# A change to a kernel

A Trainium2 kernel in Tile. Each change is traced through the code before it is run; then its result is given, and at the end why.

## The inputs

From the reference program:

~~~python
kernel_name = 'mk_decoder_preln_d1_seqx_r4_6cbac6'
~~~

The reference program's inputs, by name, type and shape:

~~~text
x: float32 [4, 512, 256]
ctx_1024: float32 [4, 1601, 256]
mask_BxSxS2_bk1: bool [4, 512, 1601]
L0_attn_W_in: float32 [1024, 256]
L0_attn_W_conv: float32 [512, 1, 4]
L0_attn_b_conv: float32 [512]
L0_attn_W_x: float32 [32, 512]
L0_attn_W_dt: float32 [512, 512]
L0_attn_b_dt: float32 [512]
L0_attn_W_out: float32 [256, 512]
L0_attn_A_log: float32 [512, 16]
L0_attn_D: float32 [512]
L0_xattn_Wq: float32 [256, 256]
L0_xattn_bq: float32 [256]
L0_xattn_Wk: float32 [256, 256]
L0_xattn_bk: float32 [256]
L0_xattn_Wv: float32 [256, 256]
L0_xattn_bv: float32 [256]
L0_xattn_Wo: float32 [256, 256]
L0_xattn_bo: float32 [256]
L0_ffn_Wg: float32 [8, 256]
L0_ffn_W1: float32 [8, 704, 256]
L0_ffn_W2: float32 [8, 704, 256]
L0_ffn_W3: float32 [8, 256, 704]
~~~

## The kernel

This version passes the check below. Parts that the changes do not touch are left out, as marked.

~~~python
from contextlib import ExitStack
import concourse.bass as bass
import concourse.tile as tile
from concourse import mybir
from concourse.bass import IndirectOffsetOnAxis
F32 = mybir.dt.float32
FPR = mybir.dt.float32r
BF = mybir.dt.bfloat16
U8 = mybir.dt.uint8
I32 = mybir.dt.int32
U32 = mybir.dt.uint32
AF = mybir.ActivationFunctionType
ALU = mybir.AluOpType
AX = mybir.AxisListType
PSUM = bass.MemoryType.PSUM
DRAM = bass.MemoryType.DRAM
MULT, ADD, SUB, MAX, MIN = ALU.mult, ALU.add, ALU.subtract, ALU.max, ALU.min
NB, S, D, DI, NS = 4, 512, 256, 512, 16
CK, WIN = 1601, 512
NE, H = 8, 704
T = NB * S
CAP, NTL = 640, 5
XGR = 2048
ROW = D + 2
EPS = 1e-5
NEG = -1.0e9
C_BCONV, C_WCONV, C_ALOG, C_D, C_BDT, C_BQ, C_BK, C_BV, C_END = 0, 4, 20, 84, 88, 92, 94, 96, 98
def body(tc, x, ctx, mask, small, bo, winT, wdtT, wxB, woutT, wqT, wkT, wv, woT, wgT, w12, w3, out):
    nc = tc.nc
    V, G, A, P, SP = nc.vector, nc.gpsimd, nc.scalar, nc.tensor, nc.sync
    main = ExitStack()
    dp = main.enter_context(tc.tile_pool(name="dram", bufs=1, space=DRAM))
    x2d = dp.tile([T, D], F32, name="x2d")
    xg = dp.tile([NE * XGR, ROW], F32, name="xg")
    const = main.enter_context(tc.tile_pool(name="const", bufs=1))
    def ct(shape, dt, name):
        return const.tile(shape, dt, tag=name, name=name)
    ph = ExitStack()
    wts = ph.enter_context(tc.tile_pool(name="wts", bufs=1))
    sb = ph.enter_context(tc.tile_pool(name="sb", bufs=1))
    def wt(shape, name, dt=F32):
        return wts.tile(shape, dt, tag=name, name=name)
    A.preload_act_table_set("natural_log_exp_and_others")
    xt = {}
    def load_x(b):
        xt[b] = sb.tile([128, 4, D], F32, tag="xt", bufs=3, name=f"xt{b}")
        SP.dma_start(xt[b], x[b * S:(b + 1) * S, :].rearrange("(c p) d -> p c d", p=128))
    load_x(0)
    w_in = wt([128, 2, 1024], "w_in")
    for j in range(2):
        SP.dma_start(w_in[:, :, j * 512:(j + 1) * 512], winT[:, :, j * 512:(j + 1) * 512])
    sm = ct([128, C_END], F32, "sm")
    SP.dma_start(sm, small)
    w_dt = wt([128, 4, 512], "w_dt")
    SP.dma_start(w_dt, wdtT)
    w_xB = wt([128, 4, 16], "w_xB")
    SP.dma_start(w_xB, wxB)
    load_x(1)
    w_out = wt([128, 4, D], "w_out")
    SP.dma_start(w_out, woutT)
    w_q = ct([128, 2, D], F32, "w_q")
    SP.dma_start(w_q, wqT)
    w_k = ct([128, 2, D], F32, "w_k")
    SP.dma_start(w_k, wkT)
    w_g = ct([128, 2, NE], F32, "w_g")
    SP.dma_start(w_g, wgT)
    ident = ct([128, 128], F32, "ident")
    G.memset(ident, 1.0)
    G.affine_select(ident, ident, [[-1, 128]], ALU.is_equal, 0.0, base=0, channel_multiplier=1)
    half = ct([128, 4], F32, "half")
    G.memset(half, -0.5)
    negA = ct([128, 4, NS], F32, "negA")
    A.activation(negA.rearrange("p a b -> p (a b)"), sm[:, C_ALOG:C_ALOG + 64], AF.Exp)
    V.tensor_scalar(negA.rearrange("p a b -> p (a b)"), negA.rearrange("p a b -> p (a b)"), -1.0, None, MULT)
    flags = ct([128, 24], F32, "flags")
    G.memset(flags, 0.0)
    ones_bf = ct([128, 128], BF, "ones_bf")
    G.memset(ones_bf, 1.0)
    tri_bf = ct([128, 128], BF, "tri_bf")
    G.affine_select(tri_bf, ones_bf, [[1, 128]], ALU.is_gt, 0.0, base=0, channel_multiplier=-1)
    negi_bf = ct([128, 128], BF, "negi_bf")
    G.memset(negi_bf, NEG)
    G.affine_select(negi_bf, negi_bf, [[-1, 128]], ALU.is_equal, 0.0, base=0, channel_multiplier=1)
    iota8 = ct([128, 8], F32, "iota8")
    G.iota(iota8, [[1, 8]], base=0, channel_multiplier=0, allow_small_or_imprecise_dtypes=True)
    base8 = ct([128, 8], F32, "base8")
    G.iota(base8, [[XGR, 8]], base=0, channel_multiplier=0, allow_small_or_imprecise_dtypes=True)
    tokid = ct([128, 16], I32, "tokid")
    G.iota(tokid, [[128, 16]], base=0, channel_multiplier=1)
    kc1 = ct([128, 13], F32, "kc1")
    G.iota(kc1, [[-128, 13]], base=2048, channel_multiplier=-1, allow_small_or_imprecise_dtypes=True)
    kc2 = ct([128, 13], F32, "kc2")
    G.iota(kc2, [[128, 13]], base=1, channel_multiplier=1, allow_small_or_imprecise_dtypes=True)
    macc = ct([128, NE], BF, "macc")
    G.memset(macc, 0.0)
    wvo = ct([128, 2, D], F32, "wvo")
    bob = ct([128, D], F32, "bob")
    def cp(eng, o, i):
        if eng == "a":
            A.activation(o, i, AF.Identity)
        elif eng == "v":
            V.tensor_copy(o, i)
        else:
            G.tensor_copy(o, i)
    psb = ph.enter_context(tc.tile_pool(name="psb", bufs=3, space=PSUM))
    psm = ph.enter_context(tc.tile_pool(name="psm", bufs=3, space=PSUM))
    pst = ph.enter_context(tc.tile_pool(name="pst", bufs=2, space=PSUM))
    def mm_ps(name):
        return psm.tile([128, 512], F32, tag="mm", name=name)
    def tp_ps(name):
        return pst.tile([128, 512], F32, tag="tp", name=name)
    fill = sb.tile([128, ROW], F32, tag="fill", name="fill")
    G.memset(fill, 0.0)
    G.iota(fill[:, D + 1:D + 2].bitcast(I32), [[0, 1]], base=T, channel_multiplier=1)
    for e in range(NE):
        for j in range(NTL):
            SP.dma_start(xg[e * XGR + j * 128:e * XGR + (j + 1) * 128, :], fill)
    SP.dma_start(out[T:T + 128, :], fill[:, 0:D])
    wvt = sb.tile([128, 2, D], F32, tag="fx", bufs=3, name="wvt")
    SP.dma_start(wvt, wv)
    wot = sb.tile([128, 2, D], F32, tag="fx", bufs=3, name="wot")
    SP.dma_start(wot, woT)
    bor = sb.tile([1, D], F32, tag="bor", name="bor")
    SP.dma_start(bor, bo)
    onesr = sb.tile([1, 128], F32, tag="onesr", name="onesr")
    G.memset(onesr, 1.0)
    def prep_w():
        ps = mm_ps("ps_wvo")
        for j in range(2):
            for c in range(2):
                P.matmul(ps[:, j * D:(j + 1) * D], wvt[:, c, j * 128:(j + 1) * 128], wot[:, c, :],
                         start=c == 0, stop=c == 1)
        cp("v", wvo.rearrange("p a b -> p (a b)"), ps)
        bvb = sb.tile([128, 2, 128], F32, tag="p", bufs=2, name="bvb")
        for c in range(2):
            V.tensor_copy(bvb[:, c, :], sm[:, C_BV + c:C_BV + c + 1].to_broadcast([128, 128]))
        ps = mm_ps("ps_bo")
        for c in range(2):
            P.matmul(ps[:, 0:D], bvb[:, c, :], wot[:, c, :], start=c == 0, stop=False)
        P.matmul(ps[:, 0:D], onesr, bor, start=False, stop=True)
        cp("v", bob, ps[:, 0:D])
    def rstd_of(var, n):
        t = sb.tile([128, n], F32, tag=f"rs{n}", bufs=3, name="rs")
        V.tensor_scalar(t, var, EPS, None, ADD)
        r = sb.tile([128, n], F32, tag=f"rr{n}", bufs=3, name="rr")
        G.tensor_tensor(r, t, half[:, 0:n], ALU.pow)
        return r
    def ln(dst, src):
        st = sb.tile([128, 6], F32, tag="st", bufs=3, name="st")
        V.bn_stats(st, src)
        mv = sb.tile([128, 2], F32, tag="mv", bufs=3, name="mv")
        V.bn_aggr(mv, st)
        r = rstd_of(mv[:, 1:2], 1)
        V.tensor_scalar(dst, src, mv[:, 0:1], r, SUB, MULT)
    st8 = {}
    def a_steps(b):
        L = []
        xn = {}
        def s_ln(tt):
            def f():
                xn[tt] = sb.tile([128, D], F32, tag="xn", bufs=4, name=f"xn{b}_{tt}")
                ln(xn[tt], xt[b][:, tt, :])
            return f
        def s_tp():
            d = st8.setdefault(b, {})
            d["xnT"] = sb.tile([128, 2, S], F32, tag="fx", bufs=3, name=f"xnT{b}")
            for c in range(2):
                ps = tp_ps(f"ps_xnT{b}{c}")
                for tt in range(4):
                    P.transpose(ps[:, tt * 128:(tt + 1) * 128], xn[tt][:, c * 128:(c + 1) * 128], ident)
                cp("a" if c else "v", d["xnT"][:, c, :], ps)
        def s_in(j):
            def f():
                d = st8[b]
                if j == 0:
                    d["xsr"] = sb.tile([128, 8, S], F32, tag="xsr", bufs=2, name=f"xsr{b}")
                ps = mm_ps(f"ps_in{b}{j}")
                for c in range(2):
                    P.matmul(ps, w_in[:, c, j * 128:(j + 1) * 128], d["xnT"][:, c, :], start=c == 0, stop=c == 1)
                o = d["xsr"][:, j, :]
                if j >= 4:
                    cp("a", o, ps)
                else:
                    w = C_WCONV + 4 * j
                    A.activation(o, ps, AF.Identity, bias=sm[:, C_BCONV + j:C_BCONV + j + 1], scale=sm[:, w + 3:w + 4])
                    for s in range(1, 4):
                        V.scalar_tensor_tensor(o[:, s:], ps[:, 0:S - s], sm[:, w + 3 - s:w + 4 - s], o[:, s:], MULT, ADD)
            return f
        def s_silu():
            d = st8[b]
            f = d["xsr"].rearrange("p a b -> p (a b)")
            A.activation(f, f, AF.Silu)
        def s_B():
            d = st8[b]
            d["B"] = sb.tile([128, 4, NS], F32, tag="B", bufs=2, name=f"B{b}")
            ps = tp_ps(f"ps_B{b}")
            for tt in range(4):
                for k in range(4):
                    P.matmul(ps[:, tt * NS:(tt + 1) * NS], d["xsr"][:, k, tt * 128:(tt + 1) * 128], w_xB[:, k, :],
                             start=k == 0, stop=k == 3)
            cp("v", d["B"].rearrange("p a b -> p (a b)"), ps[:, 0:64])
        def s_dt(j):
            def f():
                d = st8[b]
                if j == 0:
                    d["zb"] = sb.tile([128, 4, S], F32, tag="zb", bufs=1, name=f"zb{b}")
                    d["dt"] = sb.tile([128, 4, S], F32, tag="dt", bufs=2, name=f"dt{b}")
                ps = mm_ps(f"ps_dt{b}{j}")
                for k in range(4):
                    P.matmul(ps, w_dt[:, k, j * 128:(j + 1) * 128], d["xsr"][:, k, :], start=k == 0, stop=k == 3)
                V.tensor_scalar(d["zb"][:, j, :], ps, sm[:, C_BDT + j:C_BDT + j + 1], None, ADD)
            return f
        def s_sp(h):
            def f():
                d = st8[b]
                z = d["zb"][:, 2 * h:2 * h + 2, :].rearrange("p a b -> p (a b)")
                t = d["dt"][:, 2 * h:2 * h + 2, :].rearrange("p a b -> p (a b)")
                xs = d["xsr"][:, 2 * h:2 * h + 2, :].rearrange("p a b -> p (a b)")
                G.tensor_scalar(t, z, 40.0, -1e30, MIN, MAX)
                A.activation(t, t, AF.Exp)
                A.activation(t, t, AF.Ln, bias=1.0)
                V.tensor_tensor(t, t, z, MAX)
                V.tensor_tensor(z, t, xs, MULT)
            return f
        def s_uT(tt):
            def f():
                d = st8[b]
                if tt == 0:
                    d["uT"] = sb.tile([128, 4, DI], F32, tag="uT", bufs=2, name=f"uT{b}")
                ps = tp_ps(f"ps_uT{b}{tt}")
                for j in range(4):
                    P.transpose(ps[:, j * 128:(j + 1) * 128], d["zb"][:, j, tt * 128:(tt + 1) * 128], ident)
                cp("a" if tt % 2 else "v", d["uT"][:, tt, :], ps)
            return f
# ... lines 235 to 237 left out
    BENG = "aagaaga"
    cnt = [0]
    def s_n(b, n):
        d = st8[b]
        a = sb.tile([128, 4, S], F32, tag="a", bufs=2, name=f"a{b}_{n}")
# ... lines 243 to 245 left out
        for tt in range(4):
            t = sb.tile([128, DI], F32, tag="bt", bufs=5, name=f"bt{b}_{n}_{tt}")
# ... lines 248 to 257 left out
        for j in range(4):
            ps = psb.tile([128, 512], F32, tag="b", name=f"ps_b{b}_{n}_{j}")
# ... lines 260 to 265 left out
        else:
            if n == 1:
                d["S"] = sb.tile([128, 4, S], F32, tag="S", bufs=2, name=f"S{b}")
            s = d["S"].rearrange("p a b -> p (a b)")
            G.tensor_tensor(s, d["h0"] if n == 1 else s, f, ADD)
    def k_steps(b):
        L = []
        d = st8.setdefault(b, {})
        def s_cnt(qt):
            def f():
                m = sb.tile([128, 1664], BF, tag="mk", bufs=1, name=f"mk{b}{qt}")
                G.memset(m[:, CK:1664], 1.0)
                G.dma_start(m[:, 0:CK], mask[b * S + qt * 128:b * S + (qt + 1) * 128, :])
                if qt == 0:
                    d["cs"] = sb.tile([128, 13], F32, tag="cs", name=f"cs{b}")
                ps = tp_ps(f"ps_cnt{b}{qt}")
                for kc in range(13):
                    P.matmul(ps[:, kc:kc + 1], m[:, kc * 128:(kc + 1) * 128], ones_bf[:, 0:1], start=True, stop=True)
                if qt == 0:
                    V.tensor_copy(d["cs"], ps[:, 0:13])
                else:
                    V.tensor_tensor(d["cs"], ps[:, 0:13], d["cs"], ADD)
            return f
        def s_win():
            t = sb.tile([128, 2, 13], F32, tag="kt", name=f"kt{b}")
            V.scalar_tensor_tensor(t[:, 0, :], d["cs"], S - 0.5, kc1, ALU.is_lt, MULT)
            V.scalar_tensor_tensor(t[:, 1, :], d["cs"], S - 0.5, kc2, ALU.is_lt, MULT)
            m = sb.tile([128, 2], F32, tag="km", name=f"km{b}")
# ... lines 294 to 297 left out
            r = sb.tile([1, 4], F32, tag="kr", name=f"kr{b}")
# ... lines 299 to 303 left out
            ki = sb.tile([1, 1], I32, tag="ki", bufs=2, name=f"ki{b}")
# ... lines 305 to 307 left out
            d["cx"] = sb.tile([128, 4, D], F32, tag="fx", bufs=3, name=f"cx{b}")
            SP.dma_start(d["cx"], ctx[b, bass.ds(k0, WIN), :].rearrange("(c p) d -> p c d", p=128))
            d["mw"] = sb.tile([128, 4, WIN], BF, tag="mw", name=f"mw{b}")
            G.dma_start(d["mw"], mask[b * S:(b + 1) * S, bass.ds(k0, WIN)].rearrange("(c p) k -> p c k", p=128))
        def s_cT():
            d["cxT"] = sb.tile([128, 2, WIN], F32, tag="fx", bufs=3, name=f"cxT{b}")
            for c in range(2):
                ps = tp_ps(f"ps_cxT{b}{c}")
                for kc in range(4):
                    P.transpose(ps[:, kc * 128:(kc + 1) * 128], d["cx"][:, kc, c * 128:(c + 1) * 128], ident)
                cp("a" if c else "v", d["cxT"][:, c, :], ps)
        def s_K(j):
            def f():
                if j == 0:
                    d["KT"] = sb.tile([128, 2, WIN], F32, tag="KT", name=f"KT{b}")
                ps = mm_ps(f"ps_K{b}{j}")
                for c in range(2):
                    P.matmul(ps, w_k[:, c, j * 128:(j + 1) * 128], d["cxT"][:, c, :], start=c == 0, stop=c == 1)
                A.activation(d["KT"][:, j, :], ps, AF.Identity, bias=sm[:, C_BK + j:C_BK + j + 1])
            return f
        def s_V(h):
            def f():
                if h == 0:
                    d["VT"] = sb.tile([128, 4, D], F32, tag="VT", name=f"VT{b}")
                ps = mm_ps(f"ps_V{b}{h}")
                for i in range(2):
                    kc = 2 * h + i
                    for c in range(2):
                        P.matmul(ps[:, i * D:(i + 1) * D], d["cxT"][:, c, kc * 128:(kc + 1) * 128], wvo[:, c, :],
                                 start=c == 0, stop=c == 1)
                V.tensor_tensor(d["VT"][:, 2 * h:2 * h + 2, :], ps.rearrange("p (a b) -> p a b", a=2),
                                bob.unsqueeze(1).to_broadcast([128, 2, D]), ADD)
# ... lines 340 to 342 left out
    def f_steps(b):
        L = []
        d = st8[b]
        def s_y(j):
            def f():
                V.scalar_tensor_tensor(d["S"][:, j, :], d["xsr"][:, j, :], sm[:, C_D + j:C_D + j + 1], d["S"][:, j, :], MULT, ADD)
                V.tensor_tensor(d["S"][:, j, :], d["S"][:, j, :], d["xsr"][:, 4 + j, :], MULT)
            return f
        def s_out(tt):
            def f():
                ps = mm_ps(f"ps_out{b}{tt}")
                for j in range(4):
                    P.matmul(ps[:, 0:D], d["S"][:, j, tt * 128:(tt + 1) * 128], w_out[:, j, :], start=j == 0, stop=j == 3)
                x2 = xt[b][:, tt, :]
                V.tensor_tensor(x2, ps[:, 0:D], x2, ADD)
                r0 = b * S + tt * 128
                SP.dma_start(x2d[r0:r0 + 128, :], x2)
                d[f"x2n{tt}"] = sb.tile([128, D], F32, tag="xn", bufs=4, name=f"x2n{b}{tt}")
                ln(d[f"x2n{tt}"], x2)
            return f
        def s_tp():
            d["x2T"] = sb.tile([128, 2, S], F32, tag="fx", bufs=3, name=f"x2T{b}")
            for c in range(2):
                ps = tp_ps(f"ps_x2T{b}{c}")
                for tt in range(4):
                    P.transpose(ps[:, tt * 128:(tt + 1) * 128], d[f"x2n{tt}"][:, c * 128:(c + 1) * 128], ident)
                cp("a" if c else "v", d["x2T"][:, c, :], ps)
        def s_Q(j):
            def f():
                if j == 0:
                    d["QT"] = sb.tile([128, 2, S], F32, tag="fx", bufs=3, name=f"QT{b}")
                ps = mm_ps(f"ps_Q{b}{j}")
                for c in range(2):
                    P.matmul(ps, w_q[:, c, j * 128:(j + 1) * 128], d["x2T"][:, c, :], start=c == 0, stop=c == 1)
                A.activation(d["QT"][:, j, :], ps, AF.Identity, bias=sm[:, C_BQ + j:C_BQ + j + 1])
            return f
        def s_att(qt):
            def f():
                ps = mm_ps(f"ps_s{b}{qt}")
                for c in range(2):
                    P.matmul(ps, d["QT"][:, c, qt * 128:(qt + 1) * 128], d["KT"][:, c, :], start=c == 0, stop=False)
                P.matmul(ps, negi_bf, d["mw"][:, qt, :], start=False, stop=True)
                nm = sb.tile([128, 3], F32, tag="nm", bufs=3, name=f"nm{b}{qt}")
                V.tensor_reduce(nm[:, 0:1], ps, AX.X, MAX, negate=True)
                V.tensor_scalar(flags[:, 4 + 4 * b + qt:5 + 4 * b + qt], nm[:, 0:1], 5e8, None, ALU.is_gt)
                p = sb.tile([128, WIN], F32, tag="p", bufs=2, name=f"p{b}{qt}")
                A.activation(p, ps, AF.Exp, bias=nm[:, 0:1], accum_out=nm[:, 1:2])
                V.reciprocal(nm[:, 2:3], nm[:, 1:2])
                pp = tp_ps(f"ps_p{b}{qt}")
                for kc in range(4):
                    P.transpose(pp[:, kc * 128:(kc + 1) * 128], p[:, kc * 128:(kc + 1) * 128], ident)
                pT = sb.tile([128, WIN], F32, tag="pT", bufs=2, name=f"pT{b}{qt}")
                cp("a", pT, pp)
                po = mm_ps(f"ps_o{b}{qt}")
                for kc in range(4):
                    P.matmul(po[:, 0:D], pT[:, kc * 128:(kc + 1) * 128], d["VT"][:, kc, :], start=kc == 0, stop=kc == 3)
                x3 = sb.tile([128, D], F32, tag="x3", bufs=2, name=f"x3{b}{qt}")
                V.scalar_tensor_tensor(x3, po[:, 0:D], nm[:, 2:3], xt[b][:, qt, :], MULT, ADD)
                r0 = b * S + qt * 128
                SP.dma_start(out[r0:r0 + 128, :], x3)
                d[f"x3{qt}"] = x3
            return f
        def s_route(qt):
            def f():
                i = 4 * b + qt
                x3 = d[f"x3{qt}"]
                rows = sb.tile([128, 2, ROW], F32, tag="rows", bufs=2, name=f"rows{i}")
                xn = rows[:, 0, 0:D]
                ln(xn, x3)
                V.tensor_copy(rows[:, 1, 0:D], xn)
                pt = tp_ps(f"ps_x3T{i}")
                for c in range(2):
                    P.transpose(pt[:, c * 128:(c + 1) * 128], rows[:, 0, c * 128:(c + 1) * 128], ident)
                xT = sb.tile([128, 2, 128], F32, tag="xT", bufs=2, name=f"xT{i}")
                cp("a", xT.rearrange("p a b -> p (a b)"), pt[:, 0:256])
                pg = tp_ps(f"ps_g{i}")
                for c in range(2):
                    P.matmul(pg[:, 0:NE], xT[:, c, :], w_g[:, c, :], start=c == 0, stop=c == 1)
                sc = sb.tile([128, NE], F32, tag="sc", bufs=3, name=f"sc{i}")
                V.tensor_copy(sc, pg[:, 0:NE])
                mx = sb.tile([128, 8], F32, tag="mx", bufs=3, name=f"mx{i}")
                V.max(mx, sc)
                ix = sb.tile([128, 8], U32, tag="ix", bufs=3, name=f"ix{i}")
                V.max_index(ix, mx, sc)
                ixf = sb.tile([128, 2], F32, tag="ixf", bufs=3, name=f"ixf{i}")
                V.tensor_copy(ixf, ix[:, 0:2])
                oh = sb.tile([128, 2, NE], F32, tag="oh", bufs=3, name=f"oh{i}")
                for k in range(2):
                    V.tensor_scalar(oh[:, k, :], iota8, ixf[:, k:k + 1], None, ALU.is_equal)
                m = sb.tile([128, NE], BF, tag="m", bufs=3, name=f"m{i}")
                V.tensor_tensor(m, oh[:, 0, :], oh[:, 1, :], ADD)
                pr = tp_ps(f"ps_r{i}")
                P.matmul(pr[:, 0:NE], tri_bf, m, start=True, stop=False)
                P.matmul(pr[:, 0:NE], ones_bf, macc, start=False, stop=True)
                V.tensor_tensor(macc, macc, m, ADD)
                rk = sb.tile([128, NE], F32, tag="rk", bufs=3, name=f"rk{i}")
                V.tensor_tensor(rk, pr[:, 0:NE], base8, ADD)
                V.tensor_tensor(oh, oh, rk.unsqueeze(1).to_broadcast([128, 2, NE]), MULT)
                sl = sb.tile([128, 2], F32, tag="sl", bufs=3, name=f"sl{i}")
                V.tensor_reduce(sl, oh, AX.X, ADD)
                si = sb.tile([128, 2], U32, tag="si", bufs=3, name=f"si{i}")
                V.tensor_copy(si, sl)
                for k in range(2):
                    V.tensor_copy(rows[:, k, D:D + 1], mx[:, k:k + 1])
                    V.tensor_copy(rows[:, k, D + 1:D + 2].bitcast(I32), tokid[:, i:i + 1])
                    G.indirect_dma_start(xg[:, :], IndirectOffsetOnAxis(ap=si[:, k:k + 1], axis=0), rows[:, k, :], None)
            return f
        L += [s_y(j) for j in range(4)] + [s_out(t) for t in range(4)] + [s_tp, s_Q(0), s_Q(1)]
        for q in range(4):
            L += [s_att(q), s_route(q)]
        return L
    for f in a_steps(0):
        f()
    prep_w()
    for b in range(NB):
# ... lines 458 to 464 left out
        side += k_steps(b)
        done = 0
        for n in range(NS):
            s_n(b, n)
            upto = min(len(side), (n + 1) * len(side) // (NS - 1))
            for f in side[done:upto]:
                f()
            done = upto
    for f in f_steps(NB - 1):
        f()
    ps = tp_ps("ps_tot")
    P.matmul(ps[:, 0:NE], ones_bf, macc, start=True, stop=True)
    tot = sb.tile([128, NE], F32, tag="sc", bufs=3, name="tot")
    V.tensor_scalar(tot, ps[:, 0:NE], CAP + 0.5, None, ALU.is_gt)
    V.tensor_reduce(flags[:, 20:21], tot, AX.X, MAX)
    fm = sb.tile([128, 1], F32, tag="fm", name="fm")
    V.tensor_reduce(fm, flags, AX.X, MAX)
    ps = tp_ps("ps_fl")
    P.transpose(ps[0:1, 0:128], fm, ident)
    bad_f = ct([1, 1], F32, "bad_f")
    V.tensor_reduce(bad_f, ps[0:1, 0:128], AX.X, MAX)
    bad_i = ct([1, 1], I32, "bad_i")
    V.tensor_copy(bad_i, bad_f)
    ph.close()
    mo = ExitStack()
    mw = mo.enter_context(tc.tile_pool(name="mw", bufs=1))
    pg = mo.enter_context(tc.tile_pool(name="pg", bufs=3, space=PSUM))
    py = mo.enter_context(tc.tile_pool(name="py", bufs=2, space=PSUM))
    HT = CAP // 2
    def split(hi, lo, src, eh="a", el="g"):
        cp(eh, hi, src)
        {"g": G, "v": V}[el].tensor_tensor(lo, src, hi.bitcast(F32), SUB)
    def load_w(e):
        wa = mw.tile([128, 2, 2 * H], F32, tag="wa", bufs=2, name=f"wa{e}")
        SP.dma_start(wa, w12[e])
        wb = mw.tile([128, 6, D], F32, tag="wb", bufs=2, name=f"wb{e}")
        SP.dma_start(wb, w3[e])
        xr = mw.tile([128, NTL, ROW], F32, tag="xr", bufs=2, name=f"xr{e}")
        SP.dma_start(xr, xg[e * XGR:e * XGR + CAP, :].rearrange("(j p) d -> p j d", p=128))
        return wa, wb, xr
    def prep(e, wa, wb, xr):
        wah = mw.tile([128, 2, 2 * H], FPR, tag="wah", bufs=2, name=f"wah{e}")
        wal = mw.tile([128, 2, 2 * H], FPR, tag="wal", bufs=2, name=f"wal{e}")
        for c in range(2):
            split(wah[:, c, :], wal[:, c, :], wa[:, c, :])
        wbh = mw.tile([128, 6, D], FPR, tag="wbh", bufs=2, name=f"wbh{e}")
        wbl = mw.tile([128, 6, D], FPR, tag="wbl", bufs=2, name=f"wbl{e}")
        split(wbh.rearrange("p a b -> p (a b)"), wbl.rearrange("p a b -> p (a b)"), wb.rearrange("p a b -> p (a b)"))
        xh = mw.tile([128, 2, CAP], FPR, tag="xh", bufs=2, name=f"xh{e}")
        xl = mw.tile([128, 2, CAP], FPR, tag="xl", bufs=2, name=f"xl{e}")
        for j in range(NTL):
            ps = py.tile([128, 512], F32, tag="y", name=f"ps_xe{e}{j}")
            for c in range(2):
                P.transpose(ps[:, c * 128:(c + 1) * 128], xr[:, j, c * 128:(c + 1) * 128], ident)
            pv = ps[:, 0:256].rearrange("p (a b) -> p a b", a=2)
            cs = slice(j * 128, (j + 1) * 128)
            A.activation(xh[:, :, cs], pv, AF.Copy)
            V.tensor_tensor(xl[:, :, cs], pv, xh[:, :, cs].bitcast(F32), SUB)
        return wah, wal, wbh, wbl, xh, xl
    def three(ps, wh, wl, xh, xl, cols):
        k = 0
        for c in range(2):
            for w, xx in ((wh, xh), (wh, xl), (wl, xh)):
                for h in range(2):
                    P.matmul(ps[:, h, 0:HT], w[:, c, cols], xx[:, c, h * HT:(h + 1) * HT], start=k == 0, stop=k == 5)
                k += 1
    def expert(e, xr, wah, wal, wbh, wbl, xh, xl):
        gh = mw.tile([128, 6, CAP], FPR, tag="gh", bufs=1, name=f"gh{e}")
        gl = mw.tile([128, 6, CAP], FPR, tag="gl", bufs=1, name=f"gl{e}")
        def v2(ap):
            return ap.rearrange("p (a b) -> p a b", a=2)
        for hc in range(6):
            pg_ = pg.tile([128, 2, 512], F32, tag="g", name=f"ps_g{e}{hc}")
            three(pg_, wah, wal, xh, xl, slice(hc * 256, hc * 256 + 128))
            sg = mw.tile([128, CAP], F32, tag="sg", bufs=2, name=f"sg{e}{hc}")
            g = mw.tile([128, CAP], F32, tag="gg", bufs=2, name=f"gg{e}{hc}")
            if hc < 5:
                pu = pg.tile([128, 2, 512], F32, tag="g", name=f"ps_u{e}{hc}")
                three(pu, wah, wal, xh, xl, slice(hc * 256 + 128, hc * 256 + 256))
                A.activation(v2(sg), pg_[:, :, 0:HT], AF.Silu)
                V.tensor_tensor(v2(g), pu[:, :, 0:HT], v2(sg), MULT)
                A.activation(gh[:, hc, :], g, AF.Copy)
                V.tensor_tensor(gl[:, hc, :], g, gh[:, hc, :].bitcast(F32), SUB)
            else:
                A.activation(v2(sg)[0:64], pg_[0:64, :, 0:HT], AF.Silu)
                V.tensor_tensor(v2(g)[0:64], pg_[64:128, :, 0:HT], v2(sg)[0:64], MULT)
                A.activation(gh[0:64, hc, :], g[0:64, :], AF.Copy)
                V.tensor_tensor(gh[64:128, hc, :], g[0:64, :], gh[0:64, hc, :].bitcast(F32), SUB)
        for j in range(NTL):
            ps = py.tile([128, 512], F32, tag="y", name=f"ps_y{e}{j}")
            cs = slice(j * 128, (j + 1) * 128)
            k = 0
            for hc in range(5):
                for gg, ww in ((gh, wbh), (gh, wbl), (gl, wbh)):
                    P.matmul(ps[:, 0:D], gg[:, hc, cs], ww[:, hc, :], start=k == 0, stop=False)
                    k += 1
            P.matmul(ps[:, 0:D], gh[:, 5, cs], wbh[:, 5, :], start=False, stop=False)
            P.matmul(ps[:, 0:D], gh[0:64, 5, cs], wbl[0:64, 5, :], start=False, stop=True)
            y = mw.tile([128, D], F32, tag="y", bufs=3, name=f"y{e}{j}")
            V.tensor_scalar(y, ps[:, 0:D], xr[:, j, D:D + 1], None, MULT)
            G.indirect_dma_start(out[:, :], IndirectOffsetOnAxis(ap=xr[:, j, D + 1:D + 2].bitcast(U32), axis=0), y, None,
                                 compute_op=ADD, bounds_check=T + 127, oob_is_err=True)
    ld = {0: load_w(0), 1: load_w(1)}
    pr = {0: prep(0, *ld[0])}
    for e in range(NE):
        if e + 1 < NE:
            pr[e + 1] = prep(e + 1, *ld[e + 1])
        expert(e, ld[e][2], *pr[e])
        if e + 2 < NE:
            ld[e + 2] = load_w(e + 2)
    mo.close()
    def general():
        with tc.tile_pool(name="gk", bufs=1) as gk, tc.tile_pool(name="gs", bufs=2) as gs, \
                tc.tile_pool(name="gpm", bufs=4, space=PSUM) as gpm, tc.tile_pool(name="gpt", bufs=2, space=PSUM) as gpt:
            KC = 13
            def norm(dst, src):
                st = gs.tile([128, 6], F32, tag="st", name="st")
                V.bn_stats(st, src)
                mv = gs.tile([128, 2], F32, tag="mv", name="mv")
                V.bn_aggr(mv, st)
                t = gs.tile([128, 2], F32, tag="t", name="t")
                V.tensor_scalar(t[:, 0:1], mv[:, 1:2], EPS, None, ADD)
                G.tensor_tensor(t[:, 1:2], t[:, 0:1], half[:, 0:1], ALU.pow)
                V.tensor_scalar(dst, src, mv[:, 0:1], t[:, 1:2], SUB, MULT)
            def turn(dst, src, n):
                ps = gpt.tile([128, 512], F32, tag="tp", name="tp")
                for c in range(n):
                    P.transpose(ps[:, c * 128:(c + 1) * 128], src[:, c * 128:(c + 1) * 128], ident)
                A.activation(dst, ps[:, 0:n * 128], AF.Copy)
            for b in range(NB):
                cx = gk.tile([128, KC, D], F32, tag="cx", name="cx")
                G.memset(cx[:, 12, :], 0.0)
                SP.dma_start(cx[:, 0:12, :], ctx[b, 0:1536, :].rearrange("(c p) d -> p c d", p=128))
                SP.dma_start(cx[0:CK - 1536, 12, :], ctx[b, 1536:CK, :])
                cxT = gk.tile([128, 2, KC * 128], F32, tag="cxT", name="cxT")
                for kc in range(KC):
                    ps = gpt.tile([128, 512], F32, tag="tp", name="tp")
                    for c in range(2):
                        P.transpose(ps[:, c * 128:(c + 1) * 128], cx[:, kc, c * 128:(c + 1) * 128], ident)
                    A.activation(cxT[:, :, kc * 128:(kc + 1) * 128], ps[:, 0:256].rearrange("p (a b) -> p a b", a=2), AF.Copy)
                KT = gk.tile([128, 2, KC * 128], F32, tag="KT", name="KT")
                VT = gk.tile([128, KC, D], F32, tag="VT", name="VT")
                for j in range(2):
                    for k in range(0, KC * 128, 416):
                        ps = gpm.tile([128, 512], F32, tag="mm", name="mm")
# ... lines 610 to 612 left out
                for kc in range(KC):
                    ps = gpm.tile([128, 512], F32, tag="mm", name="mm")
                    for c in range(2):
                        P.matmul(ps[:, 0:D], cxT[:, c, kc * 128:(kc + 1) * 128], wvo[:, c, :], start=c == 0, stop=c == 1)
                    V.tensor_tensor(VT[:, kc, :], ps[:, 0:D], bob, ADD)
                with tc.For_i(0, S, 128) as i:
                    x2 = gs.tile([128, D], F32, tag="x2", name="x2")
                    SP.dma_start(x2, x2d[bass.ds(i + b * S, 128), :])
                    mk = gs.tile([128, CK], U8, tag="mk", name="mk")
                    SP.dma_start(mk, mask[bass.ds(i + b * S, 128), :])
                    xn = gs.tile([128, D], F32, tag="xn", name="xn")
                    norm(xn, x2)
                    xT = gs.tile([128, 2, 128], F32, tag="xT", name="xT")
                    turn(xT.rearrange("p a b -> p (a b)"), xn, 2)
                    QT = gs.tile([128, 2, 128], F32, tag="QT", name="QT")
                    for j in range(2):
                        ps = gpm.tile([128, 512], F32, tag="mm", name="mm")
# ... lines 630 to 632 left out
                    nmk = gk.tile([128, CK], F32, tag="nmk", name="nmk")
                    V.tensor_scalar(nmk, mk, -1.0, 1.0, MULT, ADD)
                    s = gk.tile([128, KC * 128], F32, tag="s", name="s")
                    for k in range(0, CK, 512):
                        w = min(512, CK - k)
                        ps = gpm.tile([128, 512], F32, tag="mm", name="mm")
                        for c in range(2):
# ... lines 640 to 642 left out
                    nm = gs.tile([128, 3], F32, tag="nm", name="nm")
# ... lines 644 to 647 left out
                    pT = gk.tile([128, KC, 128], F32, tag="pT", name="pT")
# ... lines 649 to 651 left out
                    po = gpm.tile([128, 512], F32, tag="mm", name="po")
                    for kc in range(KC):
                        P.matmul(po[:, 0:D], pT[:, kc, :], VT[:, kc, :], start=kc == 0, stop=kc == KC - 1)
                    acc = gs.tile([128, D], F32, tag="acc", name="acc")
                    V.scalar_tensor_tensor(acc, po[:, 0:D], nm[:, 2:3], x2, MULT, ADD)
                    x3n = gs.tile([128, D], F32, tag="xn", name="x3n")
                    norm(x3n, acc)
                    x3T = gs.tile([128, 2, 128], F32, tag="xT", name="x3T")
                    turn(x3T.rearrange("p a b -> p (a b)"), x3n, 2)
                    ps = gpm.tile([128, 512], F32, tag="mm", name="mm")
                    for c in range(2):
                        P.matmul(ps[:, 0:NE], x3T[:, c, :], w_g[:, c, :], start=c == 0, stop=c == 1)
                    sc = gs.tile([128, NE], F32, tag="sc", name="sc")
                    V.tensor_copy(sc, ps[:, 0:NE])
                    mx = gs.tile([128, 8], F32, tag="mx", name="mx")
                    V.max(mx, sc)
                    ix = gs.tile([128, 8], U32, tag="ix", name="ix")
                    V.max_index(ix, mx, sc)
                    ixf = gs.tile([128, 2], F32, tag="ixf", name="ixf")
                    V.tensor_copy(ixf, ix[:, 0:2])
                    wd = gs.tile([128, NE], F32, tag="wd", name="wd")
                    w1 = gs.tile([128, NE], F32, tag="w1", name="w1")
# ... lines 674 to 676 left out
                    for e in range(NE):
                        wa = gs.tile([128, 2, 2 * H], F32, tag="wa", name="wa")
                        SP.dma_start(wa, w12[e])
                        wb = gs.tile([128, 6, D], F32, tag="wb", name="wb")
                        SP.dma_start(wb, w3[e])
                        py = gpt.tile([128, 512], F32, tag="y", bufs=1, name="py")
                        for hc in range(6):
                            n = 128 if hc < 5 else 64
                            pp = gpm.tile([128, 512], F32, tag="mm", name="pp")
                            for c in range(2):
                                P.matmul(pp[:, 0:128], wa[:, c, hc * 256:hc * 256 + 128], x3T[:, c, :], start=c == 0, stop=c == 1)
                            if hc < 5:
                                pu = gpm.tile([128, 512], F32, tag="mm", name="pu")
                                for c in range(2):
                                    P.matmul(pu[:, 0:128], wa[:, c, hc * 256 + 128:hc * 256 + 256], x3T[:, c, :], start=c == 0, stop=c == 1)
                                up = pu[:, 0:128]
                            else:
                                up = pp[64:128, 0:128]
                            g = gs.tile([128, 128], F32, tag="g", name="g")
                            A.activation(g[0:n, :], pp[0:n, 0:128], AF.Silu)
                            V.tensor_tensor(g[0:n, :], up, g[0:n, :], MULT)
                            P.matmul(py[:, 0:D], g[0:n, :], wb[0:n, hc, :], start=hc == 0, stop=hc == 5)
                        V.scalar_tensor_tensor(acc, py[:, 0:D], wd[:, e:e + 1], acc, MULT, ADD)
                    SP.dma_start(out[bass.ds(i + b * S, 128), :], acc)
    bad = nc.values_load(bad_i[0:1, 0:1], min_val=0, max_val=1)
    with tc.If(bad != 0):
        general()
    main.close()
def layout(i):
    import numpy as np
    def pm(a, n):
        return np.ascontiguousarray(a.reshape(n, 128, -1).transpose(1, 0, 2))
    def col(v):
        return v.reshape(-1, 128).T
    small = np.concatenate([
        col(i["L0_attn_b_conv"]),
        i["L0_attn_W_conv"].reshape(4, 128, 4).transpose(1, 0, 2).reshape(128, 16),
        i["L0_attn_A_log"].reshape(4, 128, 16).transpose(1, 0, 2).reshape(128, 64),
        col(i["L0_attn_D"]), col(i["L0_attn_b_dt"]), col(i["L0_xattn_bq"]), col(i["L0_xattn_bk"]), col(i["L0_xattn_bv"]),
    ], axis=1)
    w1, w2 = i["L0_ffn_W1"].transpose(0, 2, 1), i["L0_ffn_W2"].transpose(0, 2, 1)
    both = np.concatenate([np.concatenate([w1[:, :, h:h + 128], w2[:, :, h:h + 128]], axis=2) for h in range(0, H, 128)], axis=2)
    w12 = np.ascontiguousarray(both.reshape(8, 2, 128, 2 * H).transpose(0, 2, 1, 3))
    w3 = i["L0_ffn_W3"].transpose(0, 2, 1)
    w3 = np.concatenate([w3, w3[:, 640:704]], axis=1).reshape(8, 6, 128, D).transpose(0, 2, 1, 3)
    return {
        "x": np.ascontiguousarray(i["x"].reshape(T, D)),
        "ctx": np.ascontiguousarray(i["ctx_1024"]),
        "mask": np.ascontiguousarray(i["mask_BxSxS2_bk1"].reshape(T, CK)),
        "small": np.ascontiguousarray(small),
        "bo": i["L0_xattn_bo"].reshape(1, D),
        "winT": pm(i["L0_attn_W_in"].T, 2), "wdtT": pm(i["L0_attn_W_dt"].T, 4),
        "wxB": pm(i["L0_attn_W_x"][16:32].T, 4), "woutT": pm(i["L0_attn_W_out"].T, 4),
        "wqT": pm(i["L0_xattn_Wq"].T, 2), "wkT": pm(i["L0_xattn_Wk"].T, 2),
        "wv": pm(i["L0_xattn_Wv"], 2), "woT": pm(i["L0_xattn_Wo"].T, 2), "wgT": pm(i["L0_ffn_Wg"].T, 2),
        "w12": w12, "w3": np.ascontiguousarray(w3),
    }
def kernel(**inputs):
    import numpy as np
    import concourse.bacc as bacc
    from concourse.bass_utils import run_bass_kernel_spmd
    nc = bacc.Bacc("TRN2", target_bir_lowering=False, num_devices=1)
    arrays = layout({k: np.asarray(v) for k, v in inputs.items()})
    args = {n: nc.dram_tensor(n, a.shape, mybir.dt.from_np(a.dtype), kind="ExternalInput").ap() for n, a in arrays.items()}
    out = nc.dram_tensor("out", (T + 128, D), F32, kind="ExternalOutput").ap()
    with tile.TileContext(nc) as tc:
        body(tc, out=out, **args)
    r = run_bass_kernel_spmd(nc, [arrays], core_ids=[0])
    return r.results[0]["out"][:T].reshape(NB, S, D)
~~~

## The check

Each version is built for the chip and then run in the instruction-level simulator with its race detector on. The run must end, and the outputs must be finite and agree with the reference within bounds. A version can fail by a data race, a semaphore race, a deadlock, NaN or inf, wrong values, a read of memory that it has not written, or a refusal by the build. The simulator fills memory that was never written with NaN and refuses most reads of bytes that still belong to an earlier tile. Tile gives a tile its slot at its first write; tiles of one tag take their slots in the order in which the code first writes them, while other ready work may be reordered; a deadlock over slots is found when the kernel is built.

## Change 1, to the kernel above

~~~diff
--- before.py
+++ after.py
@@ -445,7 +445,9 @@
                 for k in range(2):
                     V.tensor_copy(rows[:, k, D:D + 1], mx[:, k:k + 1])
                     V.tensor_copy(rows[:, k, D + 1:D + 2].bitcast(I32), tokid[:, i:i + 1])
-                    G.indirect_dma_start(xg[:, :], IndirectOffsetOnAxis(ap=si[:, k:k + 1], axis=0), rows[:, k, :], None)
+                    g = G.indirect_dma_start(xg[:, :], IndirectOffsetOnAxis(ap=si[:, k:k + 1], axis=0), rows[:, k, :], None)
+                    tc.declare_no_dep(g.ins, group="xg", reason="the rows differ")
+                    tc.add_to_no_dep_group("xg", g.ins)
             return f
         L += [s_y(j) for j in range(4)] + [s_out(t) for t in range(4)] + [s_tp, s_Q(0), s_Q(1)]
         for q in range(4):
@@ -491,87 +493,124 @@
     pg = mo.enter_context(tc.tile_pool(name="pg", bufs=3, space=PSUM))
     py = mo.enter_context(tc.tile_pool(name="py", bufs=2, space=PSUM))
     HT = CAP // 2
-    def split(hi, lo, src, eh="a", el="g"):
-        cp(eh, hi, src)
-        {"g": G, "v": V}[el].tensor_tensor(lo, src, hi.bitcast(F32), SUB)
+    def split(hi, lo, src):
+        A.activation(hi, src, AF.Copy)
+        V.tensor_tensor(lo, src, hi.bitcast(F32), SUB)
     def load_w(e):
         wa = mw.tile([128, 2, 2 * H], F32, tag="wa", bufs=2, name=f"wa{e}")
-        SP.dma_start(wa, w12[e])
+        for c in range(2):
+            SP.dma_start(wa[:, c, :], w12[e, :, c, :])
         wb = mw.tile([128, 6, D], F32, tag="wb", bufs=2, name=f"wb{e}")
         SP.dma_start(wb, w3[e])
+        return wa, wb
+    def load_x_rows(e):
         xr = mw.tile([128, NTL, ROW], F32, tag="xr", bufs=2, name=f"xr{e}")
         SP.dma_start(xr, xg[e * XGR:e * XGR + CAP, :].rearrange("(j p) d -> p j d", p=128))
-        return wa, wb, xr
-    def prep(e, wa, wb, xr):
-        wah = mw.tile([128, 2, 2 * H], FPR, tag="wah", bufs=2, name=f"wah{e}")
-        wal = mw.tile([128, 2, 2 * H], FPR, tag="wal", bufs=2, name=f"wal{e}")
-        for c in range(2):
-            split(wah[:, c, :], wal[:, c, :], wa[:, c, :])
-        wbh = mw.tile([128, 6, D], FPR, tag="wbh", bufs=2, name=f"wbh{e}")
-        wbl = mw.tile([128, 6, D], FPR, tag="wbl", bufs=2, name=f"wbl{e}")
-        split(wbh.rearrange("p a b -> p (a b)"), wbl.rearrange("p a b -> p (a b)"), wb.rearrange("p a b -> p (a b)"))
-        xh = mw.tile([128, 2, CAP], FPR, tag="xh", bufs=2, name=f"xh{e}")
-        xl = mw.tile([128, 2, CAP], FPR, tag="xl", bufs=2, name=f"xl{e}")
-        for j in range(NTL):
-            ps = py.tile([128, 512], F32, tag="y", name=f"ps_xe{e}{j}")
-            for c in range(2):
-                P.transpose(ps[:, c * 128:(c + 1) * 128], xr[:, j, c * 128:(c + 1) * 128], ident)
-            pv = ps[:, 0:256].rearrange("p (a b) -> p a b", a=2)
-            cs = slice(j * 128, (j + 1) * 128)
-            A.activation(xh[:, :, cs], pv, AF.Copy)
-            V.tensor_tensor(xl[:, :, cs], pv, xh[:, :, cs].bitcast(F32), SUB)
-        return wah, wal, wbh, wbl, xh, xl
-    def three(ps, wh, wl, xh, xl, cols):
+        return xr
+    ld, lx, pr = {}, {}, {}
+    def prep_steps(e):
+        d = pr[e] = {}
+        def s_wa(c, h):
+            def f():
+                if c == 0 and h == 0:
+                    d["wah"] = mw.tile([128, 2, 2 * H], FPR, tag="wah", bufs=2, name=f"wah{e}")
+                    d["wal"] = mw.tile([128, 2, 2 * H], FPR, tag="wal", bufs=2, name=f"wal{e}")
+                cs = slice(h * 768, min(2 * H, h * 768 + 768))
+                split(d["wah"][:, c, cs], d["wal"][:, c, cs], ld[e][0][:, c, cs])
+            return f
+        def s_wb(h):
+            def f():
+                if h == 0:
+                    d["wbh"] = mw.tile([128, 6, D], FPR, tag="wbh", bufs=2, name=f"wbh{e}")
+                    d["wbl"] = mw.tile([128, 6, D], FPR, tag="wbl", bufs=2, name=f"wbl{e}")
+                hs = slice(h * 3, h * 3 + 3)
+                split(d["wbh"][:, hs, :], d["wbl"][:, hs, :], ld[e][1][:, hs, :])
+            return f
+        def s_x(j):
+            def f():
+                if j == 0:
+                    d["xh"] = mw.tile([128, 2, CAP], FPR, tag="xh", bufs=2, name=f"xh{e}")
+                    d["xl"] = mw.tile([128, 2, CAP], FPR, tag="xl", bufs=2, name=f"xl{e}")
+                xr = lx[e]
+                ps = py.tile([128, 512], F32, tag="y", name=f"ps_xe{e}{j}")
+                for c in range(2):
+                    P.transpose(ps[:, c * 128:(c + 1) * 128], xr[:, j, c * 128:(c + 1) * 128], ident)
+                pv = ps[:, 0:256].rearrange("p (a b) -> p a b", a=2)
+                cs = slice(j * 128, (j + 1) * 128)
+                A.activation(d["xh"][:, :, cs], pv, AF.Copy)
+                V.tensor_tensor(d["xl"][:, :, cs], pv, d["xh"][:, :, cs].bitcast(F32), SUB)
+            return f
+        return [s_wa(0, 0), s_wa(1, 0), s_x(0), s_wa(0, 1), s_wa(1, 1), s_x(1), s_x(2), s_wb(0), s_x(3), s_wb(1), s_x(4)]
+    def three(ps, d, cols):
         k = 0
         for c in range(2):
-            for w, xx in ((wh, xh), (wh, xl), (wl, xh)):
+            for w, xx in (("wah", "xh"), ("wah", "xl"), ("wal", "xh")):
                 for h in range(2):
-                    P.matmul(ps[:, h, 0:HT], w[:, c, cols], xx[:, c, h * HT:(h + 1) * HT], start=k == 0, stop=k == 5)
+                    P.matmul(ps[:, h, 0:HT], d[w][:, c, cols], d[xx][:, c, h * HT:(h + 1) * HT], start=k == 0, stop=k == 5)
                 k += 1
-    def expert(e, xr, wah, wal, wbh, wbl, xh, xl):
-        gh = mw.tile([128, 6, CAP], FPR, tag="gh", bufs=1, name=f"gh{e}")
-        gl = mw.tile([128, 6, CAP], FPR, tag="gl", bufs=1, name=f"gl{e}")
-        def v2(ap):
-            return ap.rearrange("p (a b) -> p a b", a=2)
-        for hc in range(6):
-            pg_ = pg.tile([128, 2, 512], F32, tag="g", name=f"ps_g{e}{hc}")
-            three(pg_, wah, wal, xh, xl, slice(hc * 256, hc * 256 + 128))
-            sg = mw.tile([128, CAP], F32, tag="sg", bufs=2, name=f"sg{e}{hc}")
-            g = mw.tile([128, CAP], F32, tag="gg", bufs=2, name=f"gg{e}{hc}")
-            if hc < 5:
-                pu = pg.tile([128, 2, 512], F32, tag="g", name=f"ps_u{e}{hc}")
-                three(pu, wah, wal, xh, xl, slice(hc * 256 + 128, hc * 256 + 256))
-                A.activation(v2(sg), pg_[:, :, 0:HT], AF.Silu)
-                V.tensor_tensor(v2(g), pu[:, :, 0:HT], v2(sg), MULT)
-                A.activation(gh[:, hc, :], g, AF.Copy)
-                V.tensor_tensor(gl[:, hc, :], g, gh[:, hc, :].bitcast(F32), SUB)
-            else:
-                A.activation(v2(sg)[0:64], pg_[0:64, :, 0:HT], AF.Silu)
-                V.tensor_tensor(v2(g)[0:64], pg_[64:128, :, 0:HT], v2(sg)[0:64], MULT)
-                A.activation(gh[0:64, hc, :], g[0:64, :], AF.Copy)
-                V.tensor_tensor(gh[64:128, hc, :], g[0:64, :], gh[0:64, hc, :].bitcast(F32), SUB)
-        for j in range(NTL):
-            ps = py.tile([128, 512], F32, tag="y", name=f"ps_y{e}{j}")
-            cs = slice(j * 128, (j + 1) * 128)
-            k = 0
-            for hc in range(5):
-                for gg, ww in ((gh, wbh), (gh, wbl), (gl, wbh)):
-                    P.matmul(ps[:, 0:D], gg[:, hc, cs], ww[:, hc, :], start=k == 0, stop=False)
-                    k += 1
-            P.matmul(ps[:, 0:D], gh[:, 5, cs], wbh[:, 5, :], start=False, stop=False)
-            P.matmul(ps[:, 0:D], gh[0:64, 5, cs], wbl[0:64, 5, :], start=False, stop=True)
-            y = mw.tile([128, D], F32, tag="y", bufs=3, name=f"y{e}{j}")
-            V.tensor_scalar(y, ps[:, 0:D], xr[:, j, D:D + 1], None, MULT)
-            G.indirect_dma_start(out[:, :], IndirectOffsetOnAxis(ap=xr[:, j, D + 1:D + 2].bitcast(U32), axis=0), y, None,
-                                 compute_op=ADD, bounds_check=T + 127, oob_is_err=True)
-    ld = {0: load_w(0), 1: load_w(1)}
-    pr = {0: prep(0, *ld[0])}
+    def v2(ap):
+        return ap.rearrange("p (a b) -> p a b", a=2)
+    def expert_steps(e):
+        L = []
+        d = pr[e]
+        def s_h(hc):
+            def f():
+                if hc == 0:
+                    d["gh"] = mw.tile([128, 6, CAP], FPR, tag="gh", bufs=1, name=f"gh{e}")
+                    d["gl"] = mw.tile([128, 6, CAP], FPR, tag="gl", bufs=1, name=f"gl{e}")
+                gh, gl = d["gh"], d["gl"]
+                pg_ = pg.tile([128, 2, 512], F32, tag="g", name=f"ps_g{e}{hc}")
+                three(pg_, d, slice(hc * 256, hc * 256 + 128))
+                sg = mw.tile([128, CAP], F32, tag="sg", bufs=2, name=f"sg{e}{hc}")
+                g = mw.tile([128, CAP], F32, tag="gg", bufs=2, name=f"gg{e}{hc}")
+                if hc < 5:
+                    pu = pg.tile([128, 2, 512], F32, tag="g", name=f"ps_u{e}{hc}")
+                    three(pu, d, slice(hc * 256 + 128, hc * 256 + 256))
+                    A.activation(v2(sg), pg_[:, :, 0:HT], AF.Silu)
+                    V.tensor_tensor(v2(g), pu[:, :, 0:HT], v2(sg), MULT)
+                    A.activation(gh[:, hc, :], g, AF.Copy)
+                    V.tensor_tensor(gl[:, hc, :], g, gh[:, hc, :].bitcast(F32), SUB)
+                else:
+                    A.activation(v2(sg)[0:64], pg_[0:64, :, 0:HT], AF.Silu)
+                    V.tensor_tensor(v2(g)[0:64], pg_[64:128, :, 0:HT], v2(sg)[0:64], MULT)
+                    A.activation(gh[0:64, hc, :], g[0:64, :], AF.Copy)
+                    V.tensor_tensor(gh[64:128, hc, :], g[0:64, :], gh[0:64, hc, :].bitcast(F32), SUB)
+            return f
+        def s_y(j):
+            def f():
+                gh, gl, wbh, wbl, xr = d["gh"], d["gl"], d["wbh"], d["wbl"], lx[e]
+                ps = py.tile([128, 512], F32, tag="y", name=f"ps_y{e}{j}")
+                cs = slice(j * 128, (j + 1) * 128)
+                k = 0
+                for hc in range(5):
+                    for gg, ww in ((gh, wbh), (gh, wbl), (gl, wbh)):
+                        P.matmul(ps[:, 0:D], gg[:, hc, cs], ww[:, hc, :], start=k == 0, stop=False)
+                        k += 1
+                P.matmul(ps[:, 0:D], gh[:, 5, cs], wbh[:, 5, :], start=False, stop=False)
+                P.matmul(ps[:, 0:D], gh[0:64, 5, cs], wbl[0:64, 5, :], start=False, stop=True)
+                y = mw.tile([128, D], F32, tag="y", bufs=6, name=f"y{e}{j}")
+                V.tensor_scalar(y, ps[:, 0:D], xr[:, j, D:D + 1], None, MULT)
+                i = G.indirect_dma_start(out[:, :], IndirectOffsetOnAxis(ap=xr[:, j, D + 1:D + 2].bitcast(U32), axis=0), y, None,
+                                         compute_op=ADD, bounds_check=T + 127, oob_is_err=True)
+                tc.declare_no_dep(i.ins, group=f"y{e}", reason="the rows of one expert differ")
+                tc.add_to_no_dep_group(f"y{e}", i.ins)
+            return f
+        return [s_h(h) for h in range(6)] + [s_y(j) for j in range(NTL)]
+    for e in range(2):
+        ld[e], lx[e] = load_w(e), load_x_rows(e)
+    for f in prep_steps(0):
+        f()
     for e in range(NE):
-        if e + 1 < NE:
-            pr[e + 1] = prep(e + 1, *ld[e + 1])
-        expert(e, ld[e][2], *pr[e])
+        L, M = expert_steps(e), prep_steps(e + 1) if e + 1 < NE else []
+        done = 0
+        for k, f in enumerate(L):
+            f()
+            upto = min(len(M), (k + 1) * len(M) // (len(L) - 1))
+            for g in M[done:upto]:
+                g()
+            done = upto
         if e + 2 < NE:
-            ld[e + 2] = load_w(e + 2)
+            ld[e + 2], lx[e + 2] = load_w(e + 2), load_x_rows(e + 2)
     mo.close()
     def general():
         with tc.tile_pool(name="gk", bufs=1) as gk, tc.tile_pool(name="gs", bufs=2) as gs, \
~~~

### Trace

1. The diff, hunk by hunk.
 - s_route: the scatters into `xg` join no-dependency group "xg".
 - `split`: ACT Copy, then VectorE subtract (it was GpSimd).
 - `load_w`: two DMAs for `wa`; `xr` moves to `load_x_rows`.
 - `prep` becomes 11 closures that split `wa` in column pieces, `wb` in halves and `xr` by tile.
 - `three` takes a dict.
 - `expert` becomes six `s_h` and five `s_y`; tag "y" in SBUF goes from 3 to 6 bufs; the accumulating scatters into `out` join group `y{e}`.
 - The driver interleaves expert e with the preparation of e+1.

2. Scatters into `xg`. Could two of them hit one row? The row is `rk` at the chosen expert, where rk = (earlier tokens of that expert) + 2048·e. The strict triangle `tri_bf` counts earlier tokens of the tile, and `ones_bf` with `macc` counts earlier tiles. The two choices of a token name different experts. With 2048 tokens per expert at most and XGR=2048, every (token, k) gets its own row. "the rows differ" is true here. The fills are `SP.dma_start(xg[...], fill)`, which stay outside the group, as does the reader in `load_x_rows`; the declaration names only the group, so those orders are not what it gives up.

3. `split`. ACT writes `hi` as FPR, VectorE reads `src` and `hi.bitcast(F32)` and writes `lo`. All are in SBUF, both inputs start at partition 0, and there is no PSUM operand on GpSimd. Copy replaces Identity with the same value. For `wb` the operands are [128,3,256] on both sides. Legal.

4. Column pieces of `wa`. h=0 gives 0:768, h=1 gives 768:min(1408,1536)=1408, so 640 columns. With c=0 and 1 all 2×1408 columns are written. `wb` halves cover 0:3 and 3:6. `s_x` for j=0..4 covers 0:640 of `xh` and `xl`. The two DMAs `w12[e, :, c, :]` fill both halves of `wa`, so nothing is left unwritten.

5. The interleave. L has 11 entries, M has 11, and upto = (k+1)·11//10.
 - k=0 gives 1, k=4 gives 5, k=8 gives 9, k=9 gives 11, and k=10 clamps to 11.
 - All eleven preparations of e+1 are therefore emitted before expert e+1 starts.
 - `s_wa(0,0)`, `s_x(0)` and `s_wb(0)` create their tiles before the later pieces use them.
 - For e=7, M is []; the conditional binds only to the second tuple element.
 - `pr[e]` exists when `expert_steps(e)` runs: `prep_steps(0)` was called first, and `prep_steps(e+1)` in trip e.

6. Can slots lock? `wah`, `wal`, `wbh`, `wbl`, `xh`, `xl` have 2 slots: preparing e+1=2 in trip 1 takes the slots of expert 0, whose last matmuls lie in trip 0. `wa`, `wb` and `xr` of e+2 are loaded after trip e, when `wa{e}` was split in trip e-1 and `xr{e}` is read last by `s_y(4)` and its scatter. `gh`/`gl` have one slot, freed by the `s_y` matmuls of the previous expert. PSUM tag "y" alternates between `s_x` and `s_y`, each finished by its own evacuation, so no tile waits on a later one. PSUM banks: pg 3×2 plus py 2 equals 8. No cycle.

7. Space. Bufs of "y" add 3 KiB. In `mw`: wa, wah, wal 67584; wb, wbh, wbl 36864; xr 10320; xh, xl 20480; gh, gl 30720; sg, gg 10240; y 6144; total 182352 bytes, with constants of roughly 10 KiB. The Trainium skill's SBUF page leaves about 208 KiB, or 212992 bytes. It fits.

8. Scatters into `out`, group `y{e}`, reason "the rows of one expert differ". Do they? The index is column D+1 of `xr`. A row scattered by a token holds `tokid`, unique within an expert. A row no token took still holds the fill, written by `G.iota(fill[:, D + 1:D + 2].bitcast(I32), [[0, 1]], base=T, channel_multiplier=1)`, so partition p holds T+p. The same `fill` goes to every 128-row block j. A padding row at partition p of tile 3 and one at partition p of tile 4 thus both name row 2048+p of `out`.

9. How often does that happen? 2048 tokens with two choices give 4096 assignments over 8 experts, a mean of 512. An expert with n < 512 has padding in tile 3 at p from n-384 to 127, and all of tile 4 is padding. With n=500, partitions 116..127 of both tiles name rows 2164..2175. Only eight counts of exactly 512 or more would avoid it, which means all exactly 512. With ordinary inputs some expert falls below.

10. Does anything else order the scatters of j=3 and j=4? With "y" at 6 bufs, `y{e}3` and `y{e}4` take different slots; they read different columns of `xr`; both are issued from GpSimd. The Trainium skill's DMA page says that DMAs through one queue or engine are not ordered, and that an accumulating DMA beside another access of the same bytes needs a wait on the earlier one's semaphore. The declaration drops exactly that wait, so the two read-modify-writes of row T+p are unordered.

11. What would the values be? The gate column of `fill` is 0, so `y` is 0 in those rows, and out[T:T+128] is preset from `fill[:, 0:D]`, zeros. Any order gives 0, and `[:T]` drops those rows. Hence no wrong values and no NaN; the fault is only the unordered access itself. Across experts the groups differ, so `y{e+1}` still follows `y{e}`, which the two choices of a token need.

12. Weighing. Arithmetic, slots, space and legality close. The group on `xg` rests on a true statement, the group on `out` on a false one for padding rows. A race detector that compares accesses to DRAM meets the tile 3 and tile 4 scatters of an under-filled expert with nothing between them. The remaining way to pass is that the detector accepts the declaration, which no printed line settles. The forecast is a data race on `out`, with a pass as the main alternative.

Verdict before the run: it fails with a data race (chance of passing: 44 in 100).

### Result

The version failed with a data race.

~~~text
RaceCondition: Single-core race (core 0)
READ(out) without proper synchronization with prior op WRITE(out) that updates DMASW6_49 to 112, but this READ only waited on DMASW6_49 >= 96. Both are SDMA packets (numbered per (queue, engine) ring, over the whole run, in the order their producers registered them): prior is packet #54 on SWDGE queue 0 (qPoolDynamic) engine 8; current is packet #55 on SWDGE queue 0 (qPoolDynamic) engine 8: same ring (engine 8), but no packet from #54 up to (not including) #55 carries DMB, and a bit on the later packet itself orders nothing before it. Remedy: DMB on the earlier packet (or one between them) if  [cut]
Prior Instruction I-5908 :  PL DMACopy wait:S[DVE_49]>=1045 out=[dt.float32@out_set:[[256, 2176], [1, 256]]] in=[dt.float32@y02_5904_set:[[256, 128], [1, 256]], dt.uint32@xr0_5576_set+773:[[1290, 128], [1, 1]], R[Pool_val_2175_5906]] queue=qPoolDynamic mode=Copy oob_is_err=True cce_op=AluOpType.add single_packet=False ant_dge_precooked=False  update:S[DMASW6_49]+=16
Current Instruction I-5936 :  PL DMACopy wait:S[DVE_49]>=1047 out=[dt.float32@out_set:[[256, 2176], [1, 256]]] in=[dt.float32@y03_5932_set:[[256, 128], [1, 256]], dt.uint32@xr0_5576_set+1031:[[1290, 128], [1, 1]], R[Pool_val_2175_5934]] queue=qPoolDynamic mode=Copy oob_is_err=True cce_op=AluOpType.add single_packet=False ant_dge_precooked=False  update:S[DMASW7_49]+=16
~~~

## Why change 1 failed

Another version passed the same check. Against the failing version:

~~~diff
--- before.py
+++ after.py
@@ -109,13 +109,13 @@
         return psm.tile([128, 512], F32, tag="mm", name=name)
     def tp_ps(name):
         return pst.tile([128, 512], F32, tag="tp", name=name)
-    fill = sb.tile([128, ROW], F32, tag="fill", name="fill")
+    fill = sb.tile([128, NTL, ROW], F32, tag="a", bufs=2, name="fill")
     G.memset(fill, 0.0)
-    G.iota(fill[:, D + 1:D + 2].bitcast(I32), [[0, 1]], base=T, channel_multiplier=1)
+    for j in range(NTL):
+        G.iota(fill[:, j, D + 1:D + 2].bitcast(I32), [[0, 1]], base=T + j * 128, channel_multiplier=1)
     for e in range(NE):
-        for j in range(NTL):
-            SP.dma_start(xg[e * XGR + j * 128:e * XGR + (j + 1) * 128, :], fill)
-    SP.dma_start(out[T:T + 128, :], fill[:, 0:D])
+        SP.dma_start(xg[e * XGR:e * XGR + CAP, :].rearrange("(j p) d -> p j d", p=128), fill)
+    SP.dma_start(out[T:T + CAP, :].rearrange("(j p) d -> p j d", p=128), fill[:, :, 0:D])
     wvt = sb.tile([128, 2, D], F32, tag="fx", bufs=3, name="wvt")
     SP.dma_start(wvt, wv)
     wot = sb.tile([128, 2, D], F32, tag="fx", bufs=3, name="wot")
@@ -591,7 +591,7 @@
                 y = mw.tile([128, D], F32, tag="y", bufs=6, name=f"y{e}{j}")
                 V.tensor_scalar(y, ps[:, 0:D], xr[:, j, D:D + 1], None, MULT)
                 i = G.indirect_dma_start(out[:, :], IndirectOffsetOnAxis(ap=xr[:, j, D + 1:D + 2].bitcast(U32), axis=0), y, None,
-                                         compute_op=ADD, bounds_check=T + 127, oob_is_err=True)
+                                         compute_op=ADD, bounds_check=T + CAP - 1, oob_is_err=True)
                 tc.declare_no_dep(i.ins, group=f"y{e}", reason="the rows of one expert differ")
                 tc.add_to_no_dep_group(f"y{e}", i.ins)
             return f
@@ -777,7 +777,7 @@
     nc = bacc.Bacc("TRN2", target_bir_lowering=False, num_devices=1)
     arrays = layout({k: np.asarray(v) for k, v in inputs.items()})
     args = {n: nc.dram_tensor(n, a.shape, mybir.dt.from_np(a.dtype), kind="ExternalInput").ap() for n, a in arrays.items()}
-    out = nc.dram_tensor("out", (T + 128, D), F32, kind="ExternalOutput").ap()
+    out = nc.dram_tensor("out", (T + CAP, D), F32, kind="ExternalOutput").ap()
     with tile.TileContext(nc) as tc:
         body(tc, out=out, **args)
     r = run_bass_kernel_spmd(nc, [arrays], core_ids=[0])
~~~

The rule, from the DMA skill page: an accumulating DMA reads its destination and writes it later, so another accumulate on the same bytes must wait for the earlier semaphore.

Every padding row carries the index from `base=T, channel_multiplier=1`, and the same `fill` goes to all five blocks, so padding at partition p of any tile names row T+p. The group `y{e}` with reason "the rows of one expert differ" removes the wait between those scatters. The kernel before the change declared nothing, so Tile kept it.

The message names I-5908 (`y02`, xr offset 773 = 2·258+257) and I-5936 (`y03`, 1031 = 3·258+257). The second reads `out` having waited for DMASW6_49 >= 96, while the first raises it to 112. The message prints no rows, but token rows are distinct within an expert, and the repair, which keeps the declaration and changes the padding indices, passes, so the shared rows are padding. Padding in tile 2 means that expert 0 took fewer than 384 tokens, and 256 or more if this is its first clashing pair.

The repair cures it: `base=T + j * 128` gives 640 distinct rows, and the preset of `out`, its size and the bound T+CAP-1 grow to match.

On a chip the race exists but the result is unharmed by the code: padding rows have zero inputs and gate, so each write is 0 onto 0, and `[:T]` drops them. Not run.

The trace in hindsight. The forecast was right, by the right cause: step 8 found the repeated padding row and step 10 the removed wait. Step 9 is false in "An expert with n < 512 has padding in tile 3 at p from n-384 to 127": that start holds for n from 384 to 511, while below 384 all of tile 3 is padding and tile 2 or earlier has some. Hence step 12's pair, "the tile 3 and tile 4 scatters", is not the reported one, which is tiles 2 and 3. The result settles step 12's doubt: the checker does not take the declaration on trust. Step 2's claim about `xg` is consistent with the pass, which keeps that group. The space sum of step 7, 182352 bytes, recounts.

To carry over. When accumulating scatters are declared independent because their rows differ, check the indices of the padding rows as well as the real ones, across every tile of the group.
